# A change to a kernel

A Trainium2 kernel in raw Bass. Each change is traced through the code before it is run; then its result is given, and at the end why.

## The inputs

From the reference program:

~~~python
kernel_name = 'mk_xattn_ffn_d1_seqx_r2_0ca223'
~~~

The reference program's inputs, by name, type and shape:

~~~text
x: float32 [4, 1024, 1024]
ctx_1024: float32 [4, 1024, 512]
L0_xattn_in_proj_w: float32 [1024, 512]
L0_xattn_conv_w: float32 [1024, 4]
L0_xattn_conv_b: float32 [1024]
L0_xattn_x_proj_w: float32 [64, 1024]
L0_xattn_dt_proj_w: float32 [1024, 32]
L0_xattn_dt_proj_b: float32 [1024]
L0_xattn_A_log: float32 [1024, 16]
L0_xattn_D: float32 [1024]
L0_ffn_W_base: float32 [1024, 1024]
L0_ffn_b_base: float32 [1024]
L0_ffn_W_router: float32 [8, 1024]
L0_ffn_A_w: float32 [8, 8, 1024]
L0_ffn_B_w: float32 [8, 1024, 8]
~~~

## The kernel

This version passes the check below. Parts that the changes do not touch are left out, as marked.

~~~python
import concourse.bass as bass
from concourse import mybir
from collections import namedtuple
from contextlib import ExitStack
B, L, DM, DI, DS, DR = 4, 1024, 512, 1024, 16, 32
P = 128
NE = DI // P
NK = DM // P
NC = 4
H = 512
NEX, RANK = 8, 8
NH = NEX * RANK
NT = B * L // P
NBLK = B * NE
SCALE = 16.0 / RANK
EPS = 1e-5
HUGE = 3.4028234663852886e38
FP32, BF16 = mybir.dt.float32, mybir.dt.bfloat16
ALU = mybir.AluOpType
ACT = mybir.ActivationFunctionType
LOGEXP, SILU, SOFT = "natural_log_exp_and_others", "silu_and_others", "softplus"
LATE = 9
FIRST_SPLITS = 6
FIRST_TAIL = NBLK - LATE
RING, DECAYS, STATES, PRODS, DRIVES = 4, 4, 3, 3, 2
DECAY_AT = [(n - 2) % DS for n in range(DS)]
DECAY_AT[12] = DECAY_AT[13] = 10
FRONT = [[(0, 0), (0, 1), (1, 0)], [(1, 1), (2, 0), (2, 1)], [(3, 0), (3, 1)], [(4, 0), (4, 1), (5, 0)],
         [(5, 1), (6, 0), (6, 1)], [(7, 0), (7, 1)], [], []]
def front_halves():
    table = []
    for E in range(NBLK):
        b, r = E // NE, E % NE
        table.append([((b + 1) * NE + c, h) for c, h in FRONT[r]] if b + 1 < B else [])
    return table
HALVES = front_halves()
HALF_INDEX = {u: i for i, u in enumerate(u for row in HALVES for u in row)}
SPREAD_OUT = (((2, 3, 4, 4), (5, 6, 7, 8), (9, 10, 11, 12)), (6, 10, 14), (6, 10, 15))
IN_ONE_GO = (((5,), (8,), (12,)), (7, 10, 14), (7, 10, 15))
def front_plan(E):
    return SPREAD_OUT if E < LATE and E % NE < NE - 1 else IN_ONE_GO
COMPLETE = [[U for U, h in (HALVES[E - 1][2:] if E else []) + HALVES[E][:2] if h == 1] for E in range(NBLK)]
B_ROWS = (1, 3, 6, 8, 11, 14)
ON_POOL = [tuple(n for n in B_ROWS if n != 8 or len(HALVES[E]) > 1) for E in range(NBLK)]
P_STEPS = [(E, n) for E in range(NBLK) for n in ON_POOL[E]]
D_STEPS = [(E, n) for E in range(NBLK) for n in range(DS) if n not in ON_POOL[E]]
P_INDEX = {s: i for i, s in enumerate(P_STEPS)}
D_INDEX = {s: i for i, s in enumerate(D_STEPS)}
P_BEFORE = [sum(len(ON_POOL[e]) for e in range(E)) for E in range(NBLK + 1)]
D_BEFORE = [DS * E - P_BEFORE[E] for E in range(NBLK + 1)]
SPREAD = tuple(n for n in range(DS) if n not in ON_POOL[NBLK - 1])
Places = namedtuple("Places", "turned routed gates masks sums xnT")
def after(engine, semaphore, count):
    if count <= 0:
        return
    engine.wait_ge(semaphore, count)
def half(h):
    return slice(h * H, (h + 1) * H)
def program(nc, t_in, out):
    u_d, yy_d = (nc.dram_tensor(name, (B, DI, L), FP32, kind="Internal").ap() for name in ("u_d", "yy_d"))
    bc_d = nc.dram_tensor("bc_d", (B, 2 * DS, L), FP32, kind="Internal").ap()
    x_rows, u_rows, yy_tiles, out_tiles = (
        dram.rearrange("b (k p) l -> (b k) p l", p=P) for dram in (t_in["x"], u_d, yy_d, out))
    with ExitStack() as stack:
        def sb(name, shape, dt=FP32):
            return stack.enter_context(nc.sbuf_tensor(name, shape, dt))
        def sem(name):
            return stack.enter_context(nc.semaphore(name))
# ... lines 69 to 94 left out
        x1 = sb("x1", [P, 2, DI])
        xn = sb("xn", [P, DI])
        xnT = sb("xnT", [P, NE, P])
        hl = sb("hl", [P, NH + NEX + 6])
        left = sb("left", [P, NEX + 6])
        top = sb("top", [P, 8])
        g = sb("g", [P, NH + 1])
        gT = sb("gT", [NH + 1, P])
        eps, unit, rowsum, nmean, sumsq, lnvar, rstd, nbias, egap, esum, gate1, pause = (sb(n, [P, 1]) for n in (
            "eps", "unit", "rowsum", "nmean", "sumsq", "lnvar", "rstd", "nbias", "egap", "esum", "gate1", "pause"))
        row = [stack.enter_context(nc.psum_tensor(f"row{i}", [P, L], FP32)) for i in range(2)]
        y_ps = stack.enter_context(nc.psum_tensor("y_ps", [P, L], FP32))
        bank_a = stack.enter_context(nc.psum_tensor("bank_a", [P, H], FP32))
        bank_b = stack.enter_context(nc.psum_tensor("bank_b", [P, H], FP32))
        NHX = NH + NEX
        beside = Places((bank_a, bank_a), bank_a[:, 0:NHX], bank_b[0:NH + 1, 0:P], bank_b[:, 2 * P:2 * P + 2 * NEX],
                        (bank_a, bank_a), xnT)
        alone = [Places((row[0][:, 0:H], row[0][:, H:L]), row[1][:, 0:NHX], row[1][0:NH + 1, H:H + P],
                        row[1][:, 2 * P:2 * P + 2 * NEX], (bank_a, bank_b), place)
                 for place in (xnT, conv[:, 0, :].rearrange("p (k c) -> p k c", c=P))]
        def alone_at(j):
            return alone[(j - FIRST_TAIL) % 2]
        ch_in, ident_in, w_x_in, w_bdt_in, a_in, sel_in, dense_in = (sem(n) for n in (
            "ch_in", "ident_in", "w_x_in", "w_bdt_in", "a_in", "sel_in", "dense_in"))
        ctx_in = [sem(f"ctx_in{k}") for k in range(NK)]
        w_in_in = [sem(f"w_in_in{i}") for i in range(2)]
        us_in = [sem(f"us_in{i}") for i in range(NE)]
        c_in = [sem(f"c_in{i}") for i in range(RING)]
        b_in = [sem(f"b_in{i}") for i in range(len(B_ROWS))]
        u_out = [sem(f"u_out{i}") for i in range(2)]
        res_out = [sem(f"res_out{h}") for h in range(2)]
        x_tail, yy_tail = ([sem(f"{n}{j}") for j in range(FIRST_TAIL + 1, NT)] for n in ("x_tail", "yy_tail"))
        xrow_in, bc_out, u_again_in, yy_out, x_in, yyt_in = (sem(n) for n in (
            "xrow_in", "bc_out", "u_again_in", "yy_out", "x_in", "yyt_in"))
        x0_ready, x_ready, conv_begun, conv_step, conv_done, u_ready, u_used, us_used, xd_copied = (sem(n) for n in (
            "x0_ready", "x_ready", "conv_begun", "conv_step", "conv_done", "u_ready", "u_used", "us_used", "xd_copied"))
        first_begun, first_step, first_done, conv_first = (sem(n) for n in ("first_begun", "first_step", "first_done", "conv_first"))
        split_high, split_rest, split_mid, split_rest2, split_done = (sem(n) for n in (
            "split_high", "split_rest", "split_mid", "split_rest2", "split_done"))
        first_split = sem("first_split")
        dt_ready, v_copied, delta_ready, du_ready = (sem(n) for n in ("dt_ready", "v_copied", "delta_ready", "du_ready"))
        gsum_ready, gmean_ready, gsq_ready, glnvar_ready, grstd_ready, gbias_ready, sz_ready, gate_turned, gate_copied = (
            sem(n) for n in ("gsum_ready", "gmean_ready", "gsq_ready", "glnvar_ready", "grstd_ready", "gbias_ready",
                             "sz_ready", "gate_turned", "gate_copied"))
        a_step, skip_ready, skip_used, b_ready, pool_drive, dve_drive, decay_ready, scan_done, prod_ready, summed, yy_ready = (
            sem(n) for n in ("a_step", "skip_ready", "skip_used", "b_ready", "pool_drive", "dve_drive", "decay_ready",
                             "scan_done", "prod_ready", "summed", "yy_ready"))
        consts_set, x1_ready, rowsum_ready, nmean_ready, sumsq_ready, lnvar_ready, rstd_ready, nbias_ready, xn_ready = (
            sem(n) for n in ("consts_set", "x1_ready", "rowsum_ready", "nmean_ready", "sumsq_ready", "lnvar_ready",
                             "rstd_ready", "nbias_ready", "xn_ready"))
        xn_turned, xnT_ready, ra_ready, hl_ready, top_ready, rest_masked, left_ready, egap_ready, esum_ready = (
            sem(n) for n in ("xn_turned", "xnT_ready", "ra_ready", "hl_ready", "top_ready", "rest_masked", "left_ready",
                             "egap_ready", "esum_ready"))
        gate1_ready, mask_ready, gm_ready, g_ready, g_turned, gT_ready, o_ready, res_ready = (
            sem(n) for n in ("gate1_ready", "mask_ready", "gm_ready", "g_ready", "g_turned", "gT_ready", "o_ready", "res_ready"))
        def scan_of(step):
            return step[0] * DS + step[1] + 1
        def x1_place(j):
            if j <= FIRST_TAIL:
                return x1[:, j % 2, :]
            return ctx[:, j - FIRST_TAIL - 1, :] if j <= FIRST_TAIL + NK else c_rows[:, j - FIRST_TAIL - 1 - NK, :]
        def yy_place(j):
            if j <= FIRST_TAIL:
                return xn[:, :]
            k = j - FIRST_TAIL - 1
            return b_rows[:, k, :] if k < len(B_ROWS) else drive_rows[:, k - len(B_ROWS), :]
        def front_bank(E, i):
            return bank_a if front_plan(E) is SPREAD_OUT and i != 1 else bank_b
        block = stack.enter_context(nc.Block())
        @block.sync
        def _(sp):
            def load_ctx(b, k):
                if b == 1:
                    sp.wait_ge(x0_ready, NE)
                elif b > 1:
                    sp.wait_ge(us_used, (b - 1) * 2 * NE)
                sp.dma_start(ctx[:, k, :], t_in["ctx"][b, :, k, :]).then_inc(ctx_in[k], 16)
            def load_w_in(U):
                if U >= 2:
                    if U - 2 < NE:
                        sp.wait_ge(x0_ready, U - 1)
                    else:
                        sp.wait_ge(x_ready, HALF_INDEX[U - 2, 1] + 1)
                sp.dma_start(w_in[:, U % 2, :, :], t_in["w_in"][U % NE]).then_inc(w_in_in[U % 2], 16)
            def load_xrow(E):
                after(sp, gate_turned, 2 * E)
                sp.dma_start(xrow[:, :], x_rows[E]).then_inc(xrow_in, 16)
            def store_u(U):
                sp.wait_ge(u_ready, U + 1)
                sp.dma_start(u_rows[U], decay[:, U % DECAYS, :] if U < NE else conv[:, U % 2, :]).then_inc(u_out[U % 2], 16)
            def load_us(b, s):
                if s == 0:
                    for i in range(2):
                        sp.wait_ge(u_out[i], 16 * (b + 1) * (NE // 2))
                    sp.wait_ge(x_ready, HALF_INDEX[b * NE + NE - 1, 1] + 1)
                after(sp, us_used, (b - 1) * 2 * NE + s - NE + 1)
                h, c = s // NE, s % NE
                sp.dma_start(ctx[:, c // 2, half(c % 2)], u_rows[b * NE + c][:, half(h)]).then_inc(us_in[c], 16)
            def load_u_again(E):
                sp.wait_ge(u_out[E % 2], 16 * (E // 2 + 1))
                after(sp, skip_used, E)
                sp.dma_start(skip[:, :], u_rows[E]).then_inc(u_again_in, 16)
            def store_bc(b):
                sp.wait_ge(xd_copied, 2 * b + 2)
                sp.dma_start(bc_d[b], xd[0:2 * DS, :]).then_inc(bc_out, 16)
            def load_c(q):
                if q >= NBLK * DS:
                    return
                b, n = q // (NE * DS), q % DS
                sp.wait_ge(bc_out, 16 * (b + 1))
                after(sp, prod_ready, q - RING + 1)
                sp.dma_start(c_rows[:, q % RING, :], bc_d[b, DS + n:DS + n + 1, :].to_broadcast([P, L])).then_inc(c_in[q % RING], 16)
            def load_b(b, i):
                sp.wait_ge(bc_out, 16 * (b + 1))
                last = max([0] + [P_INDEX[s] + 1 for s in P_STEPS if s[0] < b * NE and s[1] == B_ROWS[i]])
                after(sp, pool_drive, last)
                sp.dma_start(b_rows[:, i, :], bc_d[b, B_ROWS[i]:B_ROWS[i] + 1, :].to_broadcast([P, L])).then_inc(b_in[i], 16)
            def store_yy(E):
                b, e = E // NE, E % NE
                sp.wait_ge(yy_ready, E + 1)
                sp.dma_start(yy_d[b, :, e * P:(e + 1) * P].rearrange("(k p) c -> p k c", p=P),
                             yy[:, :].rearrange("p (k c) -> p k c", c=P)).then_inc(yy_out, 16)
            def load_x(j):
                if j <= FIRST_TAIL:
                    after(sp, x1_ready, 2 * j)
                    for h in range(2):
                        after(sp, res_out[h], 16 * (j - 1))
                elif j <= FIRST_TAIL + NK:
                    sp.wait_ge(us_used, (B - 1) * 2 * NE)
                else:
                    sp.wait_ge(prod_ready, NBLK * DS)
                sp.dma_start(x1_place(j), x_rows[j]).then_inc(x_in if j <= FIRST_TAIL else x_tail[j - FIRST_TAIL - 1], 16)
            def load_yy(j, stored):
                sp.wait_ge(yy_out, 16 * stored)
                if j <= FIRST_TAIL:
                    after(sp, xn_turned, 2 * j)
                else:
                    sp.wait_ge(scan_done, NBLK * DS)
                sp.dma_start(yy_place(j), yy_tiles[j]).then_inc(yyt_in if j <= FIRST_TAIL else yy_tail[j - FIRST_TAIL - 1], 16)
            def store_half(j, h):
                sp.wait_ge(res_ready, 2 * j + h + 1)
                sp.dma_start(out_tiles[j][:, half(h)], x1_place(j)[:, half(h)]).then_inc(res_out[h], 16)
            load_ctx(0, 0)
            load_w_in(0)
            for k in range(1, NK):
                load_ctx(0, k)
            sp.dma_start(ch[:, :, :], t_in["chan"]).then_inc(ch_in, 16)
            load_xrow(0)
            load_w_in(1)
            sp.dma_start(w_x[:, :, :], t_in["w_x"]).then_inc(w_x_in, 16)
            sp.dma_start(a[:, :, :], t_in["a_log"]).then_inc(a_in, 16)
            sp.dma_start(ident[:, :], t_in["ident"]).then_inc(ident_in, 16)
            sp.dma_start(w_bdt[:, :], t_in["w_bdt"]).then_inc(w_bdt_in, 16)
            sp.dma_start(sel[:, :, :], t_in["pick"]).then_inc(sel_in, 16)
            for c in range(NE):
                load_w_in(c + 2)
                store_u(c)
            for k in range(NK):
                load_ctx(1, k)
            load_u_again(0)
            store_bc(0)
            load_b(0, 0)
            load_c(0)
            load_b(0, 1)
            for i in range(1, RING - 1):
                load_c(i)
            for i in range(2, len(B_ROWS)):
                load_b(0, i)
            sp.dma_start(w_ra[:, :, :], t_in["w_ra"]).then_inc(dense_in, 16)
            sp.dma_start(w_o[:, :, :], t_in["w_o"]).then_inc(dense_in, 16)
            def section(E, m):
                b, r, j = E // NE, E % NE, E - LATE
                load_c(E * DS + m + RING - 1)
                last = r == NE - 1 and b + 1 < B
                if last:
                    if m == 4:
                        store_bc(b + 1)
                    for i, n in enumerate(B_ROWS):
                        if m == max(n + 1, 6 + i):
                            load_b(b + 1, i)
                if m == 2 and j >= 1:
                    store_half(j - 1, 1)
                if m == 3:
                    if E:
                        store_yy(E - 1)
                    if j >= -1:
                        load_x(j + 1)
                if m == 4 and j >= -1:
                    load_yy(j + 1, E if r == 0 else E - 1)
                if m == 5 and E + 1 < NBLK:
                    load_xrow(E + 1)
                if m == 7 and E + 1 < NBLK:
                    load_u_again(E + 1)
                for i, at in enumerate((7, 10, 14)):
                    if m == at and len(HALVES[E]) > i and HALVES[E][i][1] == 1 and HALVES[E][i][0] + 2 < NBLK:
                        load_w_in(HALVES[E][i][0] + 2)
                if m == 13:
                    for U in COMPLETE[E]:
                        store_u(U)
                if m == 14 and j >= 0:
                    store_half(j, 0)
                if r == NE - 2 and b + 1 < B:
                    if m == 0:
                        for s in range(NE):
                            load_us(b + 1, s)
                    if 7 <= m <= 10:
                        for s in range(NE + 2 * (m - 7), NE + 2 * (m - 7) + 2):
                            load_us(b + 1, s)
                if r == NE - 1 and m == 5 and b + 2 < B:
                    for k in range(NK):
                        load_ctx(b + 2, k)
                if E == NBLK - 1 and m == 6:
                    for j in range(FIRST_TAIL + 1, FIRST_TAIL + 1 + NK):
                        load_x(j)
            for E in range(NBLK):
                for m in range(DS):
                    section(E, m)
            store_half(FIRST_TAIL - 1, 1)
            store_yy(NBLK - 1)
            for j in range(FIRST_TAIL + 1, NT):
                load_yy(j, NBLK)
                if j > FIRST_TAIL + NK:
                    load_x(j)
# ... lines 318 to 320 left out
            for i in range(2):
                sp.wait_ge(res_out[i], 16 * NT)
                sp.wait_ge(u_out[i], 16 * NBLK // 2)
            sp.wait_ge(bc_out, 16 * B)
        @block.tensor
        def _(pe):
            freed = [None]
            freed_a = [None]
            def take_bank_a():
                if freed_a[0] is not None:
                    pe.wait_ge(*freed_a[0])
            def take_bank_b():
                if freed[0] is not None:
                    pe.wait_ge(*freed[0])
            def project(E, i, ks):
# ... lines 336 to 347 left out
                for k in ks:
                    last = nc.tensor.matmul(bank[:, :], w_in[:, U % 2, k, :], ctx[:, k, half(h)], start=(k == 0), stop=(k == NK - 1))
                if NK - 1 in ks:
                    last.then_inc(x_ready, 1)
                    (freed_a if bank is bank_a else freed)[0] = conv_done, HALF_INDEX[U, h] + 1
            def dt_half(E, h):
                take_bank_b()
                pe.wait_ge(xd_copied, 2 * (E // NE) + h + 1)
                nc.tensor.matmul(bank_b[:, :], w_bdt[96:96 + DR, E % NE * P:(E % NE + 1) * P], xd[96:96 + DR, half(h)],
                                 start=True, stop=True).then_inc(dt_ready, 1)
                freed[0] = v_copied, 2 * E + h - 1
            def turn_gate(E, h):
                take_bank_b()
                if h == 0:
                    pe.wait_ge(sz_ready, E + 1)
                for c in range(NE // 2):
                    last = nc.tensor.transpose(bank_b[:, c * P:(c + 1) * P], xrow[:, h * H + c * P:h * H + (c + 1) * P], ident[:, :])
                last.then_inc(gate_turned, 1)
                freed[0] = gate_copied, 2 * E + h + 1
            def reduce_u(b, h, cs):
                if 0 in cs:
                    take_bank_b()
                for c in cs:
                    pe.wait_ge(us_in[c], 16 * (2 * (b - 1) + h + 1))
                    last = nc.tensor.matmul(bank_b[:, :], w_x[:, c, :], ctx[:, c // 2, half(c % 2)], start=(c == 0), stop=(c == NE - 1))
                    last.then_inc(us_used, 1)
                if NE - 1 in cs:
                    freed[0] = xd_copied, 2 * b + h + 1
            def spread(E, n):
                q = E * DS + n
                if E == 0 and n == 0:
                    pe.wait_ge(first_split, FIRST_SPLITS)
                elif n == 0 and E % NE == 0:
                    pe.wait_ge(split_done, E // NE)
                after(pe, scan_done, q - 1)
                for h in range(2):
                    last = nc.tensor.matmul(row[n % 2][:, half(h)], sel[:, SPREAD.index(n), :], parts[:, E // NE % 2, half(h)], start=True, stop=True)
                last.then_inc(b_ready, 1)
            def turn_into_y(source, first, last_one):
                for i in range(NE):
                    last = nc.tensor.matmul(y_ps[:, i * P:(i + 1) * P], source[:, i * P:(i + 1) * P], ident[:, :],
                                            start=(first and i % (H // P) == 0), stop=last_one, is_transpose=True, skip_group_check=True)
                return last
            def add_skip(E):
                pe.wait_ge(skip_ready, E + 1)
                turn_into_y(skip, False, False).then_inc(skip_used, 1)
            def add_up(q):
                E, n = q // DS, q % DS
                if n == 0:
                    after(pe, yy_ready, E)
                pe.wait_ge(prod_ready, q + 1)
                turn_into_y(prod[:, q % PRODS, :], n == 0, n == DS - 1).then_inc(summed, 1)
            def turn(j, i, at, single):
                if i == 0:
                    pe.wait_ge(xn_ready, j + 1)
                if not single:
                    pe.wait_ge(xnT_ready, 2 * j - 1 + i)
                elif i == 0:
                    if j == 0:
                        take_bank_a()
# ... lines 408 to 410 left out
                for c in range(NE // 2):
                    k = (NE // 2) * i + c
                    last = nc.tensor.transpose(at.turned[i][:, c * P:(c + 1) * P], xn[:, k * P:(k + 1) * P], ident[:, :])
                last.then_inc(xn_turned, 1)
            def route(j, at):
                pe.wait_ge(xnT_ready, 2 * j + 2)
                after(pe, hl_ready, j)
                for k in range(NE):
                    last = nc.tensor.matmul(at.routed, at.xnT[:, k, :], w_ra[:, k, :], start=(k == 0), stop=(k == NE - 1))
                last.then_inc(ra_ready, 1)
            def product(j, h, ks, at, single):
                if 0 in ks and single:
                    if h == 0:
                        pe.wait_ge(hl_ready, j + 1)
                    else:
                        pe.wait_ge(res_ready, 2 * j + 1)
                elif 0 in ks:
                    pe.wait_ge(res_ready, 2 * j if j == FIRST_TAIL else 2 * j - 1 + h)
                for k in ks:
                    nc.tensor.matmul(at.sums[h][:, :], at.xnT[:, k, :], w_o[:, k, half(h)], start=(k == 0), stop=False)
            def turn_gates(j, at, single):
                pe.wait_ge(g_ready, j + 1)
                if single:
                    take_bank_b()
                nc.tensor.transpose(at.gates, g[:, :], ident[:, :]).then_inc(g_turned, 1)
                freed[0] = gT_ready, j + 1
            def experts(j, h, at):
                pe.wait_ge(gT_ready, j + 1)
                nc.tensor.matmul(at.sums[h][:, :], gT[:, :], w_bdt[0:NH + 1, half(h)], start=False, stop=True).then_inc(o_ready, 1)
            def project_first(c):
                after(pe, first_done, c - 1)
                pe.wait_ge(w_in_in[c % 2], 16 * (c // 2 + 1))
                for k in range(NK):
                    if c == 0:
                        pe.wait_ge(ctx_in[k], 16)
                    for h in range(2):
                        last = nc.tensor.matmul(row[c % 2][:, half(h)], w_in[:, c % 2, k, :], ctx[:, k, half(h)],
                                                start=(k == 0), stop=(k == NK - 1), skip_group_check=True)
                last.then_inc(x0_ready, 1)
            def reduce_first(c):
                pe.wait_ge(u_ready, c + 1)
                for h in range(2):
                    last = nc.tensor.matmul(y_ps[:, half(h)], w_x[:, c, :], decay[:, c % DECAYS, half(h)], start=(c == 0), stop=(c == NE - 1),
                                            skip_group_check=True)
                last.then_inc(u_used, 1)
# ... lines 456 to 464 left out
            for h in range(2):
                pe.wait_ge(xd_copied, h + 1)
                nc.tensor.matmul(row[0][:, half(h)], w_bdt[96:96 + DR, 0:P], xd[96:96 + DR, half(h)], start=True, stop=True).then_inc(dt_ready, 1)
            pe.wait_ge(ident_in, 16)
            pe.wait_ge(sel_in, 16)
            pe.wait_ge(delta_ready, 1)
            spread(0, 0)
            def section(E, m):
# ... lines 473 to 498 left out
                if dense:
                    if m in (6, 7, 9, 10):
                        k = 2 * (6, 7, 9, 10).index(m)
                        product(j, 0, [k, k + 1], beside, True)
                    if m == 11:
# ... lines 504 to 509 left out
                if dense:
                    if m >= 13:
                        product(j, 1, range(3 * (m - 13), min(3 * (m - 13) + 3, NE)), beside, True)
                    if m == 15:
                        experts(j, 1, beside)
# ... lines 515 to 522 left out
            add_up(NBLK * DS - 1)
            pe.wait_ge(scan_done, NBLK * DS)
            for i in range(2):
                turn(FIRST_TAIL, i, alone_at(FIRST_TAIL), False)
# ... lines 527 to 542 left out
        def _(act):
            def table(name):
                nc.scalar.preload_act_table_set(name)
            def gate_sum(E):
                act.wait_ge(xrow_in, 16 * (E + 1))
                after(act, gmean_ready, E)
                nc.scalar.activation(xrow[:, :], xrow[:, :], ACT.Copy, accum_out=gsum[:, :]).then_inc(gsum_ready, 1)
                act.wait_ge(gsum_ready, E + 1)
                after(act, gbias_ready, E)
                nc.scalar.activation(gmean[:, :], gsum[:, :], ACT.Copy, scale=-1.0 / DI).then_inc(gmean_ready, 1)
            def gate_squares(E):
                act.wait_ge(gmean_ready, E + 1)
                after(act, dve_drive, D_BEFORE[max(E - 1, 0)])
                after(act, pool_drive, P_BEFORE[max(E - 1, 0)])
                after(act, glnvar_ready, E)
                nc.scalar.activation(du[:, E % 2, :], xrow[:, :], ACT.Square, bias=gmean[:, :], accum_out=gsq[:, :]).then_inc(gsq_ready, 1)
            def gate_scale(E):
                act.wait_ge(gsq_ready, E + 1)
                after(act, grstd_ready, E)
                nc.scalar.activation(glnvar[:, :], gsq[:, :], ACT.Ln, bias=eps[:, :], scale=1.0 / DI).then_inc(glnvar_ready, 1)
                act.wait_ge(glnvar_ready, E + 1)
                after(act, sz_ready, E)
                nc.scalar.activation(grstd[:, :], glnvar[:, :], ACT.Exp, scale=-0.5).then_inc(grstd_ready, 1)
                act.wait_ge(grstd_ready, E + 1)
                nc.scalar.activation(gbias[:, :], gmean[:, :], ACT.Copy, scale=grstd[:, :]).then_inc(gbias_ready, 1)
            def gate_rows(E):
                act.wait_ge(gbias_ready, E + 1)
                nc.scalar.activation(xrow[:, :], xrow[:, :], ACT.Silu, bias=gbias[:, :], scale=grstd[:, :]).then_inc(sz_ready, 1)
            def take_gate(E, h):
                act.wait_ge(gate_turned, 2 * E + h + 1)
                after(act, yy_ready, E)
                nc.scalar.activation(gate[:, half(h)], bank_b[:, :], ACT.Copy).then_inc(gate_copied, 1)
            def take_v(E, h):
                act.wait_ge(dt_ready, 2 * E + h + 1)
                after(act, du_ready, E - 1)
                nc.scalar.activation(delta[:, E % 2, half(h)], bank_b[:, :], ACT.Identity,
                                     bias=ch[:, E % NE, NC + 1:NC + 2]).then_inc(v_copied, 1)
            def soften(E):
                if E:
                    act.wait_ge(v_copied, 2 * E)
                    nc.scalar.activation(delta[:, E % 2, :], delta[:, E % 2, :], ACT.Softplus).then_inc(delta_ready, 1)
                else:
                    act.wait_ge(dt_ready, 2)
                    nc.scalar.activation(delta[:, 0, :], row[0][:, :], ACT.Softplus, bias=ch[:, 0, NC + 1:NC + 2]).then_inc(delta_ready, 1)
            def begin_conv(E, i):
                U, h = HALVES[E][i]
                c = U % NE
                bias, tap = ch[:, c, NC:NC + 1], ch[:, c, NC - 1:NC]
                if h == 0:
                    if U >= NE + 2:
                        act.wait_ge(u_out[U % 2], 16 * (U // 2))
                    nc.scalar.activation(conv[:, U % 2, H:H + NC - 1], bias.to_broadcast([P, NC - 1]), ACT.Copy)
                act.wait_ge(x_ready, HALF_INDEX[U, h] + 1)
                new = slice(0, H) if h == 0 else slice(H + NC - 1, L)
                nc.scalar.activation(conv[:, U % 2, new], front_bank(E, i)[:, (NC - 1) * h:], ACT.Identity, bias=bias, scale=tap).then_inc(conv_begun, 1)
            def finish_u(U):
                if U >= NE:
                    act.wait_ge(conv_done, HALF_INDEX[U, 1] + 1)
                    u = conv[:, U % 2, :]
                else:
                    act.wait_ge(first_done, U + 1)
                    u = decay[:, U % DECAYS, :]
                nc.scalar.activation(u, u, ACT.Silu).then_inc(u_ready, 1)
            def take_xd(b, h):
                if b == 0:
                    act.wait_ge(u_used, NE)
                else:
                    act.wait_ge(us_used, ((b - 1) * 2 + h + 1) * NE)
                    act.wait_ge(dt_ready, 2 * NE * b)
                    act.wait_ge(bc_out, 16 * b)
                    after(act, split_rest2, b - 1)
                source = y_ps[:, half(h)] if b == 0 else bank_b[:, :]
                nc.scalar.activation(xd[:, half(h)], source, ACT.Copy).then_inc(xd_copied, 1)
            def split_first(b):
                act.wait_ge(xd_copied, 2 * b + 2)
                after(act, b_ready, D_BEFORE[(b - 1) * NE])
                nc.scalar.activation(parts[:, b % 2, :], xd[0:96, :], ACT.Copy).then_inc(split_high, 1)
            def split_second(b):
                act.wait_ge(split_rest, b)
                for p in (32, 64):
                    last = nc.scalar.activation(parts[p:p + 32, b % 2, :], xd[p:p + 32, :], ACT.Copy)
                last.then_inc(split_mid, 1)
            def split_third(b):
                act.wait_ge(split_rest2, b)
                nc.scalar.activation(parts[64:96, b % 2, :], xd[64:96, :], ACT.Copy).then_inc(split_done, 1)
            def make_decay(E, n):
                q = E * DS + n
                if n == 0:
                    act.wait_ge(delta_ready, E + 1)
                if (E, n) in P_INDEX:
                    after(act, scan_done, q - 1)
                    to = row[n % 2]
                else:
                    i = D_INDEX[E, n]
                    if i >= DECAYS:
                        act.wait_ge(scan_done, scan_of(D_STEPS[i - DECAYS]))
                    else:
                        act.wait_ge(u_out[i % 2], 16 * (NE // 2))
                    to = decay[:, i % DECAYS, :]
                nc.scalar.activation(to[:, :], delta[:, E % 2, :], ACT.Exp, scale=a[:, E % NE, n:n + 1]).then_inc(decay_ready, 1)
            def scale_skip(E):
                act.wait_ge(du_ready, E + 1)
                nc.scalar.activation(skip[:, :], skip[:, :], ACT.Copy, scale=a[:, E % NE, DS:DS + 1]).then_inc(skip_ready, 1)
            def row_sum(j):
                act.wait_ge(x1_ready, 2 * j + 2)
                after(act, xn_turned, 2 * j)
                after(act, nmean_ready, j)
                nc.scalar.activation(xn[:, :], x1_place(j), ACT.Copy, accum_out=rowsum[:, :]).then_inc(rowsum_ready, 1)
                act.wait_ge(rowsum_ready, j + 1)
                after(act, xn_ready, j)
                nc.scalar.activation(nmean[:, :], rowsum[:, :], ACT.Copy, scale=-1.0 / DI).then_inc(nmean_ready, 1)
            def squares(j):
                act.wait_ge(nmean_ready, j + 1)
                nc.scalar.activation(xn[:, :], x1_place(j), ACT.Square, bias=nmean[:, :], accum_out=sumsq[:, :]).then_inc(sumsq_ready, 1)
            def inverse_std(j):
                act.wait_ge(sumsq_ready, j + 1)
                nc.scalar.activation(lnvar[:, :], sumsq[:, :], ACT.Ln, bias=eps[:, :], scale=1.0 / DI).then_inc(lnvar_ready, 1)
                act.wait_ge(lnvar_ready, j + 1)
                nc.scalar.activation(rstd[:, :], lnvar[:, :], ACT.Exp, scale=-0.5).then_inc(rstd_ready, 1)
                act.wait_ge(rstd_ready, j + 1)
                nc.scalar.activation(nbias[:, :], nmean[:, :], ACT.Copy, scale=rstd[:, :]).then_inc(nbias_ready, 1)
            def normalise(j):
                act.wait_ge(nbias_ready, j + 1)
                nc.scalar.activation(xn[:, :], x1_place(j), ACT.Identity, bias=nbias[:, :], scale=rstd[:, :]).then_inc(xn_ready, 1)
            def take_turned(j, i, at, single):
                act.wait_ge(xn_turned, 2 * j + i + 1)
                if not single:
                    act.wait_ge(o_ready, 2 * j if j == FIRST_TAIL else 2 * j - 2)
                k = (NE // 2) * i
                nc.scalar.activation(at.xnT[:, k:k + NE // 2, :], at.turned[i][:, :], ACT.Copy).then_inc(xnT_ready, 1)
            def take_routing(j, at):
                act.wait_ge(ra_ready, j + 1)
                after(act, g_ready, j)
                nc.scalar.activation(hl[:, 0:NHX], at.routed, ACT.Copy).then_inc(hl_ready, 1)
            def exp_gap(j):
                act.wait_ge(top_ready, j + 1)
                after(act, mask_ready, j)
                nc.scalar.activation(egap[:, :], top[:, 0:1], ACT.Exp, bias=top[:, 1:2], scale=-1.0).then_inc(egap_ready, 1)
                act.wait_ge(egap_ready, j + 1)
                after(act, gate1_ready, j)
                nc.scalar.activation(esum[:, :], egap[:, :], ACT.Identity, bias=unit[:, :], scale=1.0 / SCALE).then_inc(esum_ready, 1)
            def take_gates(j, at):
                act.wait_ge(g_turned, j + 1)
                nc.scalar.activation(gT[:, :], at.gates, ACT.Copy).then_inc(gT_ready, 1)
            def begin_first(c):
                act.wait_ge(x0_ready, c + 1)
                if c >= DECAYS:
                    act.wait_ge(u_used, c - DECAYS + 1)
                    act.wait_ge(u_out[c % 2], 16 * ((c - DECAYS) // 2 + 1))
                nc.scalar.activation(decay[:, c % DECAYS, :], row[c % 2][:, :], ACT.Identity, bias=ch[:, c, NC:NC + 1],
                                     scale=ch[:, c, NC - 1:NC]).then_inc(first_begun, 1)
# ... lines 694 to 805 left out
        def _(dve):
# ... lines 807 to 810 left out
            def taps_first(c):
                dve.wait_ge(first_begun, c + 1)
                for back in range(1, NC):
                    if back > 1:
                        dve.wait_ge(first_step, c * (NC - 2) + back - 1)
                    nc.vector.scalar_tensor_tensor(decay[:, c % DECAYS, back:], row[c % 2][:, 0:L - back], ch[:, c, NC - 1 - back:NC - back],
                                                   decay[:, c % DECAYS, back:], ALU.mult, ALU.add).then_inc(first_step if back < NC - 1 else first_done, 1)
            def taps(E, i):
                U, h = HALVES[E][i]
                c, k, bank = U % NE, HALF_INDEX[U, h], front_bank(E, i)
                dve.wait_ge(conv_begun, k + 1)
                if h == 1:
                    nc.vector.scalar_tensor_tensor(conv[:, U % 2, H:H + NC - 1], bank[:, 0:NC - 1], ch[:, c, NC - 1:NC],
                                                   conv[:, U % 2, H:H + NC - 1], ALU.mult, ALU.add).then_inc(conv_first, 1)
                    dve.wait_ge(conv_first, U - NE + 1)
                for back in range(1, NC):
                    if back > 1:
                        dve.wait_ge(conv_step, k * (NC - 2) + back - 1)
                    end = min(h * H + H + back, L)
                    to = conv[:, U % 2, h * H + back:end]
                    nc.vector.scalar_tensor_tensor(to, bank[:, 0:end - h * H - back], ch[:, c, NC - 1 - back:NC - back],
                                                   to, ALU.mult, ALU.add).then_inc(conv_step if back < NC - 1 else conv_done, 1)
            def drive(E, n):
                if n == 0:
                    dve.wait_ge(du_ready, E + 1)
                dve.wait_ge(b_ready, D_INDEX[E, n] + 1)
                nc.vector.tensor_tensor(row[n % 2][:, :], du[:, E % 2, :], row[n % 2][:, :], ALU.mult).then_inc(dve_drive, 1)
            def scan(E, n):
# ... lines 839 to 848 left out
                after(dve, prod_ready, q - STATES + 1)
                nc.vector.tensor_tensor_scan(state[:, q % STATES, :], factor, term, 0.0, ALU.mult, ALU.add).then_inc(scan_done, 1)
            def gated_y(E):
                dve.wait_ge(summed, E * DS + DS)
                dve.wait_ge(gate_copied, 2 * E + 2)
                after(dve, yy_out, E * 16)
                nc.vector.tensor_tensor(yy[:, :], gate[:, :], y_ps[:, :], ALU.mult).then_inc(yy_ready, 1)
            def largest(j):
                dve.wait_ge(hl_ready, j + 1)
                after(dve, egap_ready, j)
                nc.vector.memset(pause[:, :], 0.0)
                nc.vector.max(top[:, :], hl[:, NH:NHX]).then_inc(top_ready, 1)
                dve.wait_ge(top_ready, j + 1)
                nc.vector.memset(top[:, 2:], -HUGE).then_inc(rest_masked, 1)
                dve.wait_ge(consts_set, 4)
                dve.wait_ge(rest_masked, j + 1)
                nc.vector.match_replace(left[:, :], top[:, :], hl[:, NH:], HUGE).then_inc(left_ready, 1)
            def first_gate(j):
                dve.wait_ge(esum_ready, j + 1)
                nc.vector.reciprocal(gate1[:, :], esum[:, :]).then_inc(gate1_ready, 1)
            def gates(j, at):
                dve.wait_ge(egap_ready, j + 1)
                nc.vector.tensor_scalar(at.masks[:, 0:NEX], hl[:, NH:NHX], top[:, 0:1], egap[:, :],
                                        ALU.is_equal, ALU.max).then_inc(mask_ready, 1)
                dve.wait_ge(mask_ready, j + 1)
                dve.wait_ge(left_ready, j + 1)
# ... lines 875 to 883 left out
            def add_residual(j, h, at):
                dve.wait_ge(o_ready, 2 * j + h + 1)
                x = x1_place(j)[:, half(h)]
                nc.vector.tensor_tensor(x, x, at.sums[h][:, :], ALU.add).then_inc(res_ready, 1)
            dve.wait_ge(ch_in, 16)
            for c in range(NE):
# ... lines 890 to 902 left out
            def section(E, m):
# ... lines 904 to 918 left out
                if dense and m == 10:
                    if r == NE - 2 and b + 1 < B:
                        dve.wait_ge(xd_copied, 2 * (b + 1) + 1)
                    elif len(HALVES[E]) > 1:
                        dve.wait_ge(conv_done, HALF_INDEX[HALVES[E][1]] + 1)
                    elif r == NE - 1 and b + 1 < B:
                        dve.wait_ge(v_copied, 2 * (E + 1))
                    else:
# ... lines 927 to 936 left out
            def choose(j):
                largest(j)
                first_gate(j)
                gates(j, alone_at(j))
            choose(FIRST_TAIL)
            for j in range(FIRST_TAIL, NT):
                add_residual(j, 0, alone_at(j))
                if j + 1 < NT:
                    choose(j + 1)
                add_residual(j, 1, alone_at(j))
        @block.gpsimd
        def _(pool):
            def make_du(E):
                pool.wait_ge(delta_ready, E + 1)
                pool.wait_ge(u_again_in, 16 * (E + 1))
                after(pool, dve_drive, D_BEFORE[max(E - 1, 0)])
                nc.gpsimd.tensor_tensor(du[:, E % 2, :], delta[:, E % 2, :], skip[:, :], ALU.mult).then_inc(du_ready, 1)
            def drive(E, n):
                i, k = P_INDEX[E, n], B_ROWS.index(n)
                if n == B_ROWS[0]:
                    pool.wait_ge(du_ready, E + 1)
                pool.wait_ge(b_in[k], 16 * (E // NE + 1))
                if i >= DRIVES:
                    pool.wait_ge(scan_done, scan_of(P_STEPS[i - DRIVES]))
                nc.gpsimd.tensor_tensor(drive_rows[:, i % DRIVES, :], du[:, E % 2, :], b_rows[:, k, :], ALU.mult).then_inc(pool_drive, 1)
            def product(q):
                pool.wait_ge(c_in[q % RING], 16 * (q // RING + 1))
                pool.wait_ge(scan_done, q + 1)
                after(pool, summed, q - PRODS + 1)
                nc.gpsimd.tensor_tensor(prod[:, q % PRODS, :], state[:, q % STATES, :], c_rows[:, q % RING, :], ALU.mult).then_inc(prod_ready, 1)
            def add_x(j, h):
                if h == 0 and j <= FIRST_TAIL:
                    pool.wait_ge(x_in, 16 * (j + 1))
                    pool.wait_ge(yyt_in, 16 * (j + 1))
                elif h == 0:
                    pool.wait_ge(x_tail[j - FIRST_TAIL - 1], 16)
                    pool.wait_ge(yy_tail[j - FIRST_TAIL - 1], 16)
                x = x1_place(j)[:, half(h)]
                nc.gpsimd.tensor_tensor(x, x, yy_place(j)[:, half(h)], ALU.add).then_inc(x1_ready, 1)
            def split_rest_of(b, first):
                if first:
                    pool.wait_ge(split_high, b)
                    pool.wait_ge(bc_out, 16 * (b + 1))
                else:
                    pool.wait_ge(split_mid, b)
                nc.gpsimd.tensor_tensor(xd[0:96, :], xd[0:96, :], parts[:, b % 2, :], ALU.subtract).then_inc(split_rest if first else split_rest2, 1)
            make_du(0)
            drive(0, B_ROWS[0])
            def section(E, m):
                b, r, j = E // NE, E % NE, E - LATE
                step = (E + (m + 2) // DS, (m + 2) % DS)
                if step in P_INDEX:
                    drive(*step)
                product(E * DS + m)
                if j >= -1 and m in (7, 10):
                    add_x(j + 1, (7, 10).index(m))
                if r == NE - 1 and b + 1 < B and m in (6, 8):
                    split_rest_of(b + 1, m == 6)
                if m == 12 and E + 1 < NBLK:
                    make_du(E + 1)
            for E in range(NBLK):
                for m in range(DS):
                    section(E, m)
            for j in range(FIRST_TAIL + 1, NT):
                for h in range(2):
                    add_x(j, h)
def kernel(**inputs):
    import numpy as np
    import concourse.bacc as bacc
    from concourse.bass_utils import run_bass_kernel_spmd as run
    i = {k: np.asarray(v) for k, v in inputs.items()}
    w_x = i["L0_xattn_x_proj_w"]
    bc = w_x[DR:]
    pick = np.zeros((96, len(SPREAD), P), np.float32)
    for k, n in enumerate(SPREAD):
        pick[n::32, k, :] = 1.0
    def by_partition(columns):
        return columns.reshape(NE, P, -1).transpose(1, 0, 2)
    w_bdt = np.zeros((P, DI), np.float32)
    w_bdt[0:NH] = i["L0_ffn_B_w"].transpose(0, 2, 1).reshape(NH, DI)
    w_bdt[NH] = i["L0_ffn_b_base"]
    w_bdt[96:96 + DR] = i["L0_xattn_dt_proj_w"].T
    w_in = i["L0_xattn_in_proj_w"].reshape(NE, P, NK, P)
    arrays = {
        "x": i["x"],
        "ctx": i["ctx_1024"].reshape(B, L, NK, P).transpose(0, 3, 2, 1),
        "w_in": w_in.transpose(0, 3, 2, 1),
# ... lines 1024 to 1034 left out
    for name, a in arrays.items():
        arrays[name] = a = np.ascontiguousarray(a)
        t[name] = nc.dram_tensor(f"in_{name}", a.shape, mybir.dt.from_np(a.dtype), kind="ExternalInput").ap()
    out = nc.dram_tensor("out", (B, L, DI), FP32, kind="ExternalOutput").ap()
    program(nc, t, out)
    r = run(nc, [{f"in_{name}": a for name, a in arrays.items()}], core_ids=[0])
    return r.results[0]["out"]
~~~

## The check

Each version is built for the chip and then run in the instruction-level simulator with its race detector on. The run must end, and the outputs must be finite and agree with the reference within bounds. A version can fail by a data race, a semaphore race, a deadlock, NaN or inf, wrong values, a read of memory that it has not written, or a refusal by the build. The simulator fills memory that was never written with NaN and refuses most reads of bytes that still belong to an earlier tile. The race detector takes semaphore waits and drains, with what follows from them, as order. Queue order serves between TensorE's matmuls and transposes, except in the row-tile case below; on another engine it does not order a compute instruction's write after an earlier compute instruction's read, whatever the distance. It also counts as data races, when nothing orders them, two engines on one PSUM bank and 32-partition quadrant, reads included; two matmuls from different row tiles of one tiling mode into one bank and quadrant; and two Pool instructions in which different Q7 cores both read or both write the same 16 partitions, the cores being counted from each operand's start partition. A wait on an engine's compute instruction covers its earlier compute instructions. Most reads of SBUF or PSUM bytes last written under another tensor's name are refused, padding included.

## Change 1, to the kernel above

~~~diff
--- before.py
+++ after.py
@@ -124,8 +124,8 @@
         u_out = [sem(f"u_out{i}") for i in range(2)]
         res_out = [sem(f"res_out{h}") for h in range(2)]
         x_tail, yy_tail = ([sem(f"{n}{j}") for j in range(FIRST_TAIL + 1, NT)] for n in ("x_tail", "yy_tail"))
-        xrow_in, bc_out, u_again_in, yy_out, x_in, yyt_in = (sem(n) for n in (
-            "xrow_in", "bc_out", "u_again_in", "yy_out", "x_in", "yyt_in"))
+        xrow_in, bc_out, u_again_in, yy_out, x_in = (sem(n) for n in (
+            "xrow_in", "bc_out", "u_again_in", "yy_out", "x_in"))
         x0_ready, x_ready, conv_begun, conv_step, conv_done, u_ready, u_used, us_used, xd_copied = (sem(n) for n in (
             "x0_ready", "x_ready", "conv_begun", "conv_step", "conv_done", "u_ready", "u_used", "us_used", "xd_copied"))
         first_begun, first_step, first_done, conv_first = (sem(n) for n in ("first_begun", "first_step", "first_done", "conv_first"))
@@ -139,6 +139,7 @@
         a_step, skip_ready, skip_used, b_ready, pool_drive, dve_drive, decay_ready, scan_done, prod_ready, summed, yy_ready = (
             sem(n) for n in ("a_step", "skip_ready", "skip_used", "b_ready", "pool_drive", "dve_drive", "decay_ready",
                              "scan_done", "prod_ready", "summed", "yy_ready"))
+        x1_tail = sem("x1_tail")
         consts_set, x1_ready, rowsum_ready, nmean_ready, sumsq_ready, lnvar_ready, rstd_ready, nbias_ready, xn_ready = (
             sem(n) for n in ("consts_set", "x1_ready", "rowsum_ready", "nmean_ready", "sumsq_ready", "lnvar_ready",
                              "rstd_ready", "nbias_ready", "xn_ready"))
@@ -154,8 +155,6 @@
                 return x1[:, j % 2, :]
             return ctx[:, j - FIRST_TAIL - 1, :] if j <= FIRST_TAIL + NK else c_rows[:, j - FIRST_TAIL - 1 - NK, :]
         def yy_place(j):
-            if j <= FIRST_TAIL:
-                return xn[:, :]
             k = j - FIRST_TAIL - 1
             return b_rows[:, k, :] if k < len(B_ROWS) else drive_rows[:, k - len(B_ROWS), :]
         def front_bank(E, i):
@@ -216,7 +215,7 @@
                              yy[:, :].rearrange("p (k c) -> p k c", c=P)).then_inc(yy_out, 16)
             def load_x(j):
                 if j <= FIRST_TAIL:
-                    after(sp, x1_ready, 2 * j)
+                    after(sp, x1_ready, 16 * j)
                     for h in range(2):
                         after(sp, res_out[h], 16 * (j - 1))
                 elif j <= FIRST_TAIL + NK:
@@ -226,11 +225,8 @@
                 sp.dma_start(x1_place(j), x_rows[j]).then_inc(x_in if j <= FIRST_TAIL else x_tail[j - FIRST_TAIL - 1], 16)
             def load_yy(j, stored):
                 sp.wait_ge(yy_out, 16 * stored)
-                if j <= FIRST_TAIL:
-                    after(sp, xn_turned, 2 * j)
-                else:
-                    sp.wait_ge(scan_done, NBLK * DS)
-                sp.dma_start(yy_place(j), yy_tiles[j]).then_inc(yyt_in if j <= FIRST_TAIL else yy_tail[j - FIRST_TAIL - 1], 16)
+                sp.wait_ge(scan_done, NBLK * DS)
+                sp.dma_start(yy_place(j), yy_tiles[j]).then_inc(yy_tail[j - FIRST_TAIL - 1], 16)
             def store_half(j, h):
                 sp.wait_ge(res_ready, 2 * j + h + 1)
                 sp.dma_start(out_tiles[j][:, half(h)], x1_place(j)[:, half(h)]).then_inc(res_out[h], 16)
@@ -279,8 +275,6 @@
                         store_yy(E - 1)
                     if j >= -1:
                         load_x(j + 1)
-                if m == 4 and j >= -1:
-                    load_yy(j + 1, E if r == 0 else E - 1)
                 if m == 5 and E + 1 < NBLK:
                     load_xrow(E + 1)
                 if m == 7 and E + 1 < NBLK:
@@ -644,7 +638,10 @@
                 act.wait_ge(du_ready, E + 1)
                 nc.scalar.activation(skip[:, :], skip[:, :], ACT.Copy, scale=a[:, E % NE, DS:DS + 1]).then_inc(skip_ready, 1)
             def row_sum(j):
-                act.wait_ge(x1_ready, 2 * j + 2)
+                if j <= FIRST_TAIL:
+                    act.wait_ge(x1_ready, 16 * (j + 1))
+                else:
+                    act.wait_ge(x1_tail, 2 * (j - FIRST_TAIL))
                 after(act, xn_turned, 2 * j)
                 after(act, nmean_ready, j)
                 nc.scalar.activation(xn[:, :], x1_place(j), ACT.Copy, accum_out=rowsum[:, :]).then_inc(rowsum_ready, 1)
@@ -965,14 +962,15 @@
                 after(pool, summed, q - PRODS + 1)
                 nc.gpsimd.tensor_tensor(prod[:, q % PRODS, :], state[:, q % STATES, :], c_rows[:, q % RING, :], ALU.mult).then_inc(prod_ready, 1)
             def add_x(j, h):
-                if h == 0 and j <= FIRST_TAIL:
-                    pool.wait_ge(x_in, 16 * (j + 1))
-                    pool.wait_ge(yyt_in, 16 * (j + 1))
-                elif h == 0:
+                if h == 0:
                     pool.wait_ge(x_tail[j - FIRST_TAIL - 1], 16)
                     pool.wait_ge(yy_tail[j - FIRST_TAIL - 1], 16)
                 x = x1_place(j)[:, half(h)]
-                nc.gpsimd.tensor_tensor(x, x, yy_place(j)[:, half(h)], ALU.add).then_inc(x1_ready, 1)
+                nc.gpsimd.tensor_tensor(x, x, yy_place(j)[:, half(h)], ALU.add).then_inc(x1_tail, 1)
+            def add_yy(j, stored):
+                pool.wait_ge(x_in, 16 * (j + 1))
+                pool.wait_ge(yy_out, 16 * stored)
+                nc.gpsimd.dma_start(x1_place(j), yy_tiles[j], accum_op=ALU.add).then_inc(x1_ready, 16)
             def split_rest_of(b, first):
                 if first:
                     pool.wait_ge(split_high, b)
@@ -988,8 +986,8 @@
                 if step in P_INDEX:
                     drive(*step)
                 product(E * DS + m)
-                if j >= -1 and m in (7, 10):
-                    add_x(j + 1, (7, 10).index(m))
+                if j >= -1 and m == 6:
+                    add_yy(j + 1, E if r == 0 else E - 1)
                 if r == NE - 1 and b + 1 < B and m in (6, 8):
                     split_rest_of(b + 1, m == 6)
                 if m == 12 and E + 1 < NBLK:
~~~

### Trace

1. Hunks in order.
- Semaphores: `yyt_in` goes.
- `x1_tail` is added, so the semaphore total is unchanged.
- `yy_place` loses its `xn` branch.
- `load_x` for j <= FIRST_TAIL waits `x1_ready` at 16*j instead of 2*j.
- `load_yy` keeps only the tail form; its waits on `xn_turned` and its increment of `yyt_in` go.
- SP `section` loses the `load_yy` at m == 4.
- `row_sum` waits `x1_ready` at 16*(j+1) up to FIRST_TAIL, and `x1_tail` at 2*(j-FIRST_TAIL) after it.
- `add_x` becomes tail-only and increments `x1_tail`.
- New `add_yy`: a Pool-issued accumulating DMA from `yy_tiles[j]` into `x1`, incrementing `x1_ready` by 16.
- Pool `section` calls it at m == 6 in place of two half-adds at m 7 and 10.

2. Constants. NT = 32, NBLK = 32, LATE = 9, FIRST_TAIL = 23. With j = E-9, `add_yy(j + 1, ...)` runs for E = 8..31, giving tiles 0..23. Tiles 24..31 use `add_x`. Together they cover all 32 once.

3. Is the accumulating DMA legal? It is issued from GpSimd, and the Trainium skill (DMA page) ties accumulation during DMA to the software descriptor generator, which is that queue. Both sides are fp32, so no cast is involved. Shapes are [128, 1024] on each side: `yy_tiles[j]` is 128 rows of L = 1024 and `x1[:, j % 2, :]` is 128 by DI = 1024. Neither side is PSUM, and no destination element repeats. The builder's handling of the keyword `accum_op` and the construction of `nc` lie outside the printed lines, so the builder's acceptance is a small residue.

4. Which stores must have landed? `store_yy(E)` writes columns e*P of every row of batch b, so tile j needs all eight blocks of its batch. At E = 8 (tile 0, r = 0), stored = 8: blocks 0..7. At E = 9 (tile 1), stored = 8. At E = 16 (tile 8), stored = 16. At E = 20 (tile 12, batch 1), 19 covers the required 16. At E = 31 (tile 23, batch 2), stored = 30 and 24 are needed. Every count suffices, and stores in flight beyond it belong to a later batch's DRAM rows.

5. Can `yy_out` reach 16*stored through partial increments of a later store? At E = 9, Pool waits 128 while `store_yy(8)` may be in flight. That store waits `yy_ready` 9, from `gated_y(8)`, which executes `after(dve, yy_out, E * 16)`, or 128. Thus the ninth store is not issued until the first eight have completed. The same line at E = 20 makes `store_yy(19)` wait for 304 first. Each threshold is met by one set of increments.

6. Accumulating DMAs hold nothing between read and write, so every other access to the slot needs order.
- Before: `load_x(j)` writes the slot, and `pool.wait_ge(x_in, 16 * (j + 1))` precedes the accumulate.
- Are two `x_in` loads ever in flight? `load_x(1)` waits `x1_ready` 16, the completion of `add_yy(0)`, which itself waited for `x_in` 16. `load_x(12)` likewise waits 192, after tile 11. So `x_in` has one load open at a time, and `x1_ready` one accumulate.
- After: ACT waits 16*(j+1), the full count, before its first read. DVE's `add_residual` follows through `o_ready`, and the store through `res_ready`.

7. Slot reuse: tile 2 reuses slot 0. `load_x(2)` waits `x1_ready` 32 and `res_out[h]` 16 for both halves, so tile 0 has been stored. In section E = 10 (j = 1), `store_half(0, 1)` is issued at m = 2 and `store_half(0, 0)` at m = 14 of E = 9, both ahead of the wait at m = 3. No later store for that half is then outstanding, so the threshold is exact. At E = 31, `load_x(23)` waits `x1_ready` 368 = 16*23, exactly tiles 0..22.

8. Does the earlier Pool wait at m = 6 close a cycle? `add_yy` comes after `product(E*16+6)`.
- That product waits for its row in `c_in`, loaded by `load_c(E * DS + m + RING - 1)` at SP's m = 3. Therefore SP is already past `store_half` at m = 2.
- Pool has also passed `product(E*16+3)`, which waits `summed` E*16+1. That add waits `yy_ready` E, so `gated_y(E-1)` is done, and the `store_yy(E-1)` wait is already satisfied.
- `load_x(j+1)` then needs the accumulate from section E-1 and output stores already issued. None needs a later Pool instruction. SP can finish m = 3 and release both Pool waits, even with r = 0 needing the newest store.
- For E = 8, `after` with count 0 returns, and the same argument supplies the store of block 7.

At r = 7, `split_rest_of` follows `add_yy` in the same trip; neither Pool wait depends on the split, since the needed SP work lies at m <= 3.

9. The removed `load_yy` waits: `yy_out` moved to Pool; `xn_turned` protected `xn` from an incoming DMA that no longer exists. The next writer of `xn` is `row_sum`, which carries `after(act, xn_turned, 2 * j)`. With two increments per tile in `turn`, that covers PE's reads of tile j-1. ACT first writes `xn` there before anything reads it, so losing the DMA leaves no unwritten read.

10. Did ACT lean on the old Pool adds for other order? Old `x1_ready` covered Pool work through m = 10; now it covers the issue point at m = 6. ACT's writes near Pool data have their own waits: `gate_squares` waits `pool_drive` and `dve_drive`; `take_v` waits `du_ready`; `scale_skip` waits `du_ready`; the split copies wait `split_rest` and `split_rest2`. Pool also loses `yyt_in`, but its writes to `prod`, `drive_rows` and `du` use `summed`, `scan_done` and `dve_drive`. No printed access depended on the removed edge.

11. Tail. For j = 24, `add_x` increments `x1_tail` twice and `row_sum(24)` waits 2; for j = 28 it waits 10; for j = 31 it waits 16, the final value. `load_yy` is called only for j from 24, so `k` runs 0..7: six `b_rows` slots, then two `drive_rows` slots, all after `scan_done` 512. `yy_place` gets no negative index from printed calls.

12. Left-out ACT, PE and DVE section lines could use `x1_ready` with an old count; no printed line does. Placement of ACT's `row_sum` is unseen, but the accumulate is issued earlier in Pool order than the adds it replaces. Arithmetic stays x plus yy in fp32, so values should agree.

13. Forecast: no fault follows from the printed lines. The riskiest new access is the accumulate into `x1[:, j % 2, :]`; `pool.wait_ge(x_in, 16 * (j + 1))` orders it after the load, and `act.wait_ge(x1_ready, 16 * (j + 1))` orders the reads after it. The remaining doubt is the builder's acceptance of the accumulating DMA and unseen uses of the changed counts. A pass is expected.

Verdict before the run: it passes the check (chance of passing: 85 in 100).

### Result

The version passed the check. It also gave the right result on a Trainium2 chip.

## Why change 1 passed

A near version failed with a semaphore race:

~~~text
SemaphoreRace: Pool (I-21367) increments semaphore 200:x1_ready from 384 to 385 and is not ordered after Activation (I-14173)'s wait for it >= 384, which can be met by Pool (I-21322) (incremented it to 384) and also by Pool (I-21322) (incremented it to 384) and this update: on hardware the wait may pass after either.
~~~

From that version to this one:

~~~diff
--- before.py
+++ after.py
@@ -140,4 +140,5 @@
             sem(n) for n in ("a_step", "skip_ready", "skip_used", "b_ready", "pool_drive", "dve_drive", "decay_ready",
                              "scan_done", "prod_ready", "summed", "yy_ready"))
+        x1_tail = sem("x1_tail")
         consts_set, x1_ready, rowsum_ready, nmean_ready, sumsq_ready, lnvar_ready, rstd_ready, nbias_ready, xn_ready = (
             sem(n) for n in ("consts_set", "x1_ready", "rowsum_ready", "nmean_ready", "sumsq_ready", "lnvar_ready",
@@ -154,6 +155,4 @@
                 return x1[:, j % 2, :]
             return ctx[:, j - FIRST_TAIL - 1, :] if j <= FIRST_TAIL + NK else c_rows[:, j - FIRST_TAIL - 1 - NK, :]
-        def sums_of_x1(j):
-            return 16 * min(j, FIRST_TAIL + 1) + 2 * max(0, j - FIRST_TAIL - 1)
         def yy_place(j):
             k = j - FIRST_TAIL - 1
@@ -217,5 +216,5 @@
             def load_x(j):
                 if j <= FIRST_TAIL:
-                    after(sp, x1_ready, sums_of_x1(j))
+                    after(sp, x1_ready, 16 * j)
                     for h in range(2):
                         after(sp, res_out[h], 16 * (j - 1))
@@ -640,5 +639,8 @@
                 nc.scalar.activation(skip[:, :], skip[:, :], ACT.Copy, scale=a[:, E % NE, DS:DS + 1]).then_inc(skip_ready, 1)
             def row_sum(j):
-                act.wait_ge(x1_ready, sums_of_x1(j + 1))
+                if j <= FIRST_TAIL:
+                    act.wait_ge(x1_ready, 16 * (j + 1))
+                else:
+                    act.wait_ge(x1_tail, 2 * (j - FIRST_TAIL))
                 after(act, xn_turned, 2 * j)
                 after(act, nmean_ready, j)
@@ -965,5 +967,5 @@
                     pool.wait_ge(yy_tail[j - FIRST_TAIL - 1], 16)
                 x = x1_place(j)[:, half(h)]
-                nc.gpsimd.tensor_tensor(x, x, yy_place(j)[:, half(h)], ALU.add).then_inc(x1_ready, 1)
+                nc.gpsimd.tensor_tensor(x, x, yy_place(j)[:, half(h)], ALU.add).then_inc(x1_tail, 1)
             def add_yy(j, stored):
                 pool.wait_ge(x_in, 16 * (j + 1))
~~~

The fragile point is the handover from tile 23, finished by a DMA, to tile 24, finished by Pool instructions. In the passing version `x1_ready` is raised only by the accumulating DMA, 16 at a time, and ends at 16*24 = 384. The tail adds raise `x1_tail` instead.

In the near version the adds also raised `x1_ready`. `sums_of_x1(24)` is 384, so Activation's wait is likely `row_sum(23)`, I-21322 likely the DMA of tile 23, and I-21367 likely the first half-add of tile 24. `add_x` waits for `x_tail` and `yy_tail`, not for that DMA's completion or Activation's wait. The message says the wait can be met with the later update included.

The deciding rule is the Trainium skill's DMA page: a DMA's engines post their increments independently, and only the full 16 means that all data landed. Fifteen of them plus one Pool increment would also give 384. That exact interleaving was not run.

Within `x1_ready`, `add_yy(j)` waits for `x_in`, and `load_x(j)` waits for `x1_ready` at 16*j, so only one accumulate is open. `row_sum` then waits 16*(j+1) through tile 23, and `x1_tail` at 2 to 16 afterwards. The code supplies these lines.

The trace in hindsight. The forecast was right. Steps 6 and 11 decided it: one accumulate open on `x1_ready`, and tail waits running from 2 to 16 on `x1_tail`. Step 10's list is too wide: `split_first` itself waits neither `split_rest` nor `split_rest2`, and its order after Pool's earlier splits comes through `take_xd`, which waits `split_rest2`. Step 11 checked the tail thresholds but never asked why the tail needs its own semaphore, which is the near version's fault. Step 10's claim that the new `x1_ready` "covers the issue point at m = 6" holds for the issue itself; the check's rule on earlier instructions speaks of an engine's instruction and not of a DMA's completion, and nothing was rested on more than that. Step 3's doubt about `accum_op` and step 12's about unseen uses of the old counts are settled for this version by the passing check. The reported correct result on the chip is consistent with that.

To carry over. When a DMA replaces compute instructions as the producer for some tiles, check whether later compute increments share its completion semaphore. Give them a separate semaphore.
